# Split-precision output projection, a deeper score ring in the last two attention slots, and moved expert-weight loads

A Trainium2 kernel in raw Bass, reviewed for correctness before it was run.

## The reference

~~~python
import numpy as np
import jax
import jax.numpy as jnp
def _softmax(x, axis=-1):
    return jax.nn.softmax(x, axis=axis)
def _gelu(x):
    return jax.nn.gelu(x, approximate=True)
def _silu(x):
    return jax.nn.silu(x)
def _sigmoid(x):
    return jax.nn.sigmoid(x)
def _layernorm(x, axis=-1, eps=1e-05):
    m = jnp.mean(x, axis=axis, keepdims=True)
    v = jnp.var(x, axis=axis, keepdims=True)
    return (x - m) / jnp.sqrt(v + eps)
def _scatter_add(tgt, idx, src, axis=0):
    return tgt.at[idx].add(src)
def _segment_sum(src, seg, n):
    return jax.ops.segment_sum(src, seg, n)
kernel_name = 'mk_prb_d1_jaxref_r4_5b9f2b'
def setup_inputs(seed: int=0):
    np.random.seed(seed)
    _w = jnp.asarray
    def _L0_attn_setup():
        import jax, jax.numpy as jnp
        import numpy as np
        HIDDEN = 256
        HEADS = 16
        HEAD_DIM = HIDDEN // HEADS
        SCALE = HEAD_DIM ** (-0.5)
        key = jax.random.key(seed)
        ks = jax.random.split(key, 9)
        init = 1.0 / np.sqrt(HIDDEN)
        hidden_states = jax.random.normal(ks[0], (8, 256, HIDDEN), dtype=jnp.float32)
        def lin(k):
            kw, kb = jax.random.split(k)
            W = jax.random.uniform(kw, (HIDDEN, HIDDEN), jnp.float32, -init, init)
            b = jax.random.uniform(kb, (HIDDEN,), jnp.float32, -init, init)
            return (W, b)
        Wq, bq = lin(ks[1])
        Wk, bk = lin(ks[2])
        Wv, bv = lin(ks[3])
        Wo, bo = lin(ks[4])
        return {'hidden_states': hidden_states, 'Wq': Wq, 'bq': bq, 'Wk': Wk, 'bk': bk, 'Wv': Wv, 'bv': bv, 'Wo': Wo, 'bo': bo}
    _L0_attn_in = _L0_attn_setup()
    def _L0_ffn_setup():
        import jax, jax.numpy as jnp
        import numpy as np
        import math
        GOLDEN_CENTER = 1.0 / math.e
        GOLDEN_LOWER = 0.5 - math.log(4.0 / 3.0)
        GOLDEN_UPPER = 0.5
        B, T, D = (4, 512, 256)
        E = 8
        I = 1024 // (E // 2)
        def _routing_weights(x, Wr, temperature):
            inh = jax.nn.sigmoid(x @ Wr / temperature)
            in_zone = (inh >= GOLDEN_LOWER) & (inh <= GOLDEN_UPPER)
            dist = jnp.abs(inh - GOLDEN_CENTER)
            w = jnp.exp(-dist / 0.1) * in_zone.astype(x.dtype)
            wsum = w.sum(axis=-1, keepdims=True)
            no_expert = wsum < 1e-08
            fb = jnp.exp(-dist / 0.3)
            _, top2 = jax.lax.top_k(fb, 2)
            fb_mask = jax.nn.one_hot(top2, E, dtype=x.dtype).sum(axis=-2)
            fb_w = fb * fb_mask
            fb_w = fb_w / jnp.clip(fb_w.sum(axis=-1, keepdims=True), 1e-08)
            w = jnp.where(no_expert, fb_w, w)
            wsum = w.sum(axis=-1, keepdims=True)
            return w / jnp.clip(wsum, 1e-08)
        key = jax.random.key(seed)
        k = jax.random.split(key, 6)
        s_d = 1.0 / math.sqrt(D)
        s_i = 1.0 / math.sqrt(I)
        return {'x': jax.random.normal(k[0], (B, T, D), jnp.float32), 'Wg': jax.random.normal(k[1], (E, D, I), jnp.float32) * s_d, 'Wu': jax.random.normal(k[2], (E, D, I), jnp.float32) * s_d, 'Wd': jax.random.normal(k[3], (E, I, D), jnp.float32) * s_i, 'Wr': jax.random.normal(k[4], (D, E), jnp.float32) * s_d, 'temperature': jnp.ones((1,), jnp.float32)}
    _L0_ffn_in = _L0_ffn_setup()
    _d = {'L0_attn_hidden_states': _L0_attn_in['hidden_states'], 'L0_attn_Wq': _L0_attn_in['Wq'], 'L0_attn_bq': _L0_attn_in['bq'], 'L0_attn_Wk': _L0_attn_in['Wk'], 'L0_attn_bk': _L0_attn_in['bk'], 'L0_attn_Wv': _L0_attn_in['Wv'], 'L0_attn_bv': _L0_attn_in['bv'], 'L0_attn_Wo': _L0_attn_in['Wo'], 'L0_attn_bo': _L0_attn_in['bo'], 'L0_ffn_Wg': _L0_ffn_in['Wg'], 'L0_ffn_Wu': _L0_ffn_in['Wu'], 'L0_ffn_Wd': _L0_ffn_in['Wd'], 'L0_ffn_Wr': _L0_ffn_in['Wr'], 'L0_ffn_temperature': _L0_ffn_in['temperature']}
    _x0 = _d['L0_attn_hidden_states']
    _d['L0_attn_hidden_states'] = jax.random.normal(jax.random.fold_in(jax.random.key(seed), 1), (2, 4096, 256), dtype=_x0.dtype)
    del _x0
    return _d
def reference(L0_attn_hidden_states, L0_attn_Wq, L0_attn_bq, L0_attn_Wk, L0_attn_bk, L0_attn_Wv, L0_attn_bv, L0_attn_Wo, L0_attn_bo, L0_ffn_Wg, L0_ffn_Wu, L0_ffn_Wd, L0_ffn_Wr, L0_ffn_temperature):
    def _L0_attn_ref(hidden_states, Wq, bq, Wk, bk, Wv, bv, Wo, bo):
        import jax, jax.numpy as jnp
        import numpy as np
        HIDDEN = 256
        HEADS = 16
        HEAD_DIM = HIDDEN // HEADS
        SCALE = HEAD_DIM ** (-0.5)
        b, s, d = hidden_states.shape
        q = (hidden_states @ Wq.T + bq).reshape(b, s, HEADS, HEAD_DIM)
        k = (hidden_states @ Wk.T + bk).reshape(b, s, HEADS, HEAD_DIM)
        v = (hidden_states @ Wv.T + bv).reshape(b, s, HEADS, HEAD_DIM)
        q = q * SCALE
        scores = jnp.einsum('bqhd,bkhd->bhqk', q, k)
        probs = jax.nn.softmax(scores.astype(jnp.float32), axis=-1).astype(scores.dtype)
        out = jnp.einsum('bhqk,bkhd->bqhd', probs, v).reshape(b, s, d)
        return out @ Wo.T + bo
    def _L0_ffn_ref(x, Wg, Wu, Wd, Wr, temperature):
        import jax, jax.numpy as jnp
        import numpy as np
        import math
        GOLDEN_CENTER = 1.0 / math.e
        GOLDEN_LOWER = 0.5 - math.log(4.0 / 3.0)
        GOLDEN_UPPER = 0.5
        B, T, D = (4, 512, 256)
        E = 8
        I = 1024 // (E // 2)
        def _routing_weights(x, Wr, temperature):
            inh = jax.nn.sigmoid(x @ Wr / temperature)
            in_zone = (inh >= GOLDEN_LOWER) & (inh <= GOLDEN_UPPER)
            dist = jnp.abs(inh - GOLDEN_CENTER)
            w = jnp.exp(-dist / 0.1) * in_zone.astype(x.dtype)
            wsum = w.sum(axis=-1, keepdims=True)
            no_expert = wsum < 1e-08
            fb = jnp.exp(-dist / 0.3)
            _, top2 = jax.lax.top_k(fb, 2)
            fb_mask = jax.nn.one_hot(top2, E, dtype=x.dtype).sum(axis=-2)
            fb_w = fb * fb_mask
            fb_w = fb_w / jnp.clip(fb_w.sum(axis=-1, keepdims=True), 1e-08)
            w = jnp.where(no_expert, fb_w, w)
            wsum = w.sum(axis=-1, keepdims=True)
            return w / jnp.clip(wsum, 1e-08)
        weights = _routing_weights(x, Wr, temperature)
        gate = jnp.einsum('btd,edi->beti', x, Wg)
        up = jnp.einsum('btd,edi->beti', x, Wu)
        h = jax.nn.silu(gate) * up
        e_out = jnp.einsum('beti,eid->betd', h, Wd)
        out = jnp.einsum('bte,betd->btd', weights, e_out)
        return out
    x = L0_attn_hidden_states
    xn = _layernorm(x, axis=-1)
    x = x + _L0_attn_ref(xn, L0_attn_Wq, L0_attn_bq, L0_attn_Wk, L0_attn_bk, L0_attn_Wv, L0_attn_bv, L0_attn_Wo, L0_attn_bo) + _L0_ffn_ref(xn, L0_ffn_Wg, L0_ffn_Wu, L0_ffn_Wd, L0_ffn_Wr, L0_ffn_temperature)
    return x
_drawn_inputs = setup_inputs
def setup_inputs(seed=0):
    import zlib
    import numpy as np
    out = dict(_drawn_inputs(seed))
    spreads = {}
    factors = {'L0_attn_Wq': 8.0,
     'L0_attn_bq': 8.0,
     'L0_attn_Wk': 8.0,
     'L0_attn_bk': 64.0,
     'L0_attn_Wv': 6.714,
     'L0_attn_bv': 2.761,
     'L0_attn_bo': 3.59}
    for name, (base, spread) in spreads.items():
        noise = np.random.default_rng([zlib.crc32(name.encode()), seed]).standard_normal(out[name].shape)
        drawn = base * np.exp(spread * noise) if base else spread * noise
        out[name] = jnp.asarray(drawn.astype(out[name].dtype))
    for name, factor in factors.items():
        out[name] = (out[name] * factor).astype(out[name].dtype)
    return out
~~~

## The kernel before

This version passed the check below.

Parts that the change does not touch are left out, as marked.

~~~python
import concourse.bass as bass
from concourse import mybir
from contextlib import ExitStack
F32 = mybir.dt.float32
BF16 = mybir.dt.bfloat16
F32R = mybir.dt.float32r
ALU = mybir.AluOpType
ACT = mybir.ActivationFunctionType
AX = mybir.AxisListType
P = 128
B, S, D = 2, 4096, 256
H, HD = 16, 16
E, FI = 8, 256
TOK = B * S
KC = D // P
GT = 512
NG = TOK // GT
TPG = GT // P
NT = TOK // P
HEADS = B * H
QB = S // GT
KB = S // P
QUAD = 4
QUADS = KB // QUAD
MAXW = 1024
MAXU = S // MAXW
UNITS = TPG * MAXU
PAIRS = ((0, 0), (0, 1), (1, 0), (1, 1), (0, 2), (2, 0))
ROWS = len(PAIRS) * HD
ROWSM = ROWS + 2
VC = 32
PRING = 2 * QUAD
SCALE = HD ** -0.5
EPS = 1e-5
CENTER, LOWER, UPPER = 0.36787944117144233, 0.5 - 0.28768207245178085, 0.5
TINY = 1e-8
DMA = 16
def tools(nc, ctx):
    def sb(name, shape, dt):
        return ctx.enter_context(nc.sbuf_tensor(name, shape, dt))
    def pb(name, shape, dt):
        return ctx.enter_context(nc.psum_tensor(name, shape, dt))
    def sem(name):
        return ctx.enter_context(nc.semaphore(name))
    return sb, pb, sem
def wait_alone(engine, sem, value, passed):
    engine.wait_ge(sem, value)
    engine.sem_inc(passed, 1)
def product(nc, out, lhs, rhs, low_low=False):
    terms = [(a, b) for k in range(len(lhs)) for a, b in ((0, 0), (0, 1), (1, 0)) + (((1, 1),) if low_low else ())]
    terms = [(k, a, b) for k in range(len(lhs)) for a, b in terms[:len(terms) // len(lhs)]]
    for n, (k, a, b) in enumerate(terms):
        last = nc.tensor.matmul(out, lhs[k][a], rhs[k][b], start=(n == 0), stop=(n == len(terms) - 1))
    return last
def setup_phase(nc, a, c):
    with ExitStack() as ctx:
        sb, pb, sem = tools(nc, ctx)
        wnat = sb("wnat", [P, 4, KC, D], F32)
        raw = [sb(f"raw{n}", [P, E, KC, FI], F32) for n in range(3)]
        wr = sb("wr", [P, KC, E], F32)
        bq, temp = sb("bq", [P, KC], F32), sb("temp", [P, 1], F32)
        psT = [pb(f"psT{i}", [P, 512], F32) for i in range(2)]
        s_w = sem("w_loaded")
        s_raw = [sem(f"experts_loaded{n}") for n in range(3)]
        s_zero = sem("zeroed")
        s_id = sem("identity_ready")
        s_const = sem("constants_ready")
        s_t = sem("weight_transposed")
        s_high = sem("high_ready")
        s_low = sem("low_ready")
        s_ehigh = sem("expert_high_ready")
        s_small = sem("small_loaded")
        block = ctx.enter_context(nc.Block())
        experts = ("Wg", "Wu", "Wd")
        def load_experts(engine, n):
            engine.dma_start(raw[n][:, :, :, :], a[experts[n]].rearrange("e (c p) i -> p e c i", p=P)).then_inc(s_raw[n], DMA)
        @block.sync
        def _(sp):
            for n, name in enumerate(("Wq", "Wk", "Wv", "Wo")):
                sp.dma_start(wnat[:, n, :, :], a[name].rearrange("(c p) i -> p c i", p=P)).then_inc(s_w, DMA)
            sp.dma_start(bq[:, :], a["bq"].rearrange("(c p) -> p c", p=P), allow_slow_non_contiguous=True).then_inc(s_small, DMA)
            sp.dma_start(c.bk[:, :], a["bk"].rearrange("(c p) -> p c", p=P), allow_slow_non_contiguous=True).then_inc(s_small, DMA)
            sp.dma_start(c.bv[:, :], a["bv"].partition_broadcast(P)).then_inc(s_small, DMA)
            sp.dma_start(c.bo[:, :], a["bo"].partition_broadcast(P)).then_inc(s_small, DMA)
            sp.dma_start(temp[:, :], a["temperature"].partition_broadcast(P)).then_inc(s_small, DMA)
            sp.dma_start(wr[:, :, :], a["Wr"].rearrange("(c p) e -> p c e", p=P)).then_inc(s_small, DMA)
        @block.gpsimd
        def _(pool):
            nc.gpsimd.memset(c.ident[:, :], 0.0).then_inc(s_zero, 1)
            nc.gpsimd.memset(c.before[:, :, :], 1.0).then_inc(s_zero, 1)
            pool.wait_ge(s_zero, 2)
            nc.gpsimd.affine_select(out=c.ident[:, :], in_=c.ident[:, :], compare_op=ALU.not_equal, fill=1.0,
                                    base=0, pattern=[[-1, P]], channel_multiplier=1).then_inc(s_id, 1)
            nc.gpsimd.affine_select(out=c.before[:, :, :], in_=c.before[:, :, :], compare_op=ALU.is_gt, fill=0.0,
                                    base=0, pattern=[[1, E], [-1, E]], channel_multiplier=0).then_inc(s_id, 1)
            pool.wait_ge(s_ehigh, 3 * 2)
            nc.gpsimd.tensor_tensor(c.experts[1][:, 2, E - 2:, :, :], raw[2][:, E - 2:, :, :], c.experts[0][:, 2, E - 2:, :, :], ALU.subtract).then_inc(s_id, 1)
        @block.tensor
        def _(pe):
            pe.wait_ge(s_id, 1)
            pe.wait_ge(s_w, 4 * DMA)
            for n in range(4):
                for i in range(KC):
                    u = KC * n + i
                    if u >= 2:
                        pe.wait_ge(s_low, u - 1)
                    for o in range(KC):
                        last = nc.tensor.transpose(psT[u % 2][:, o * P:(o + 1) * P], wnat[:, n, o, i * P:(i + 1) * P], c.ident[:, :])
                    last.then_inc(s_t, 1)
        @block.scalar
        def _(act):
            for n in range(3):
                load_experts(act, n)
            for u in range(3 * KC):
                act.wait_ge(s_t, u + 1)
                nc.scalar.activation(c.wT[u // KC][0][:, u % KC, :], psT[u % 2][:, 0:D], ACT.Identity).then_inc(s_high, 1)
            for n in range(3):
                act.wait_ge(s_raw[n], DMA)
                for e0 in (0, E // 2):
                    nc.scalar.activation(c.experts[0][:, n, e0:e0 + E // 2, :, :], raw[n][:, e0:e0 + E // 2, :, :], ACT.Identity).then_inc(s_ehigh, 1)
        @block.vector
        def _(dve):
            for n in range(3):
                for i in range(KC):
                    u = KC * n + i
                    dve.wait_ge(s_high, u + 1)
                    nc.vector.tensor_tensor(c.wT[n][1][:, i, :], psT[u % 2][:, 0:D], c.wT[n][0][:, i, :], ALU.subtract).then_inc(s_low, 1)
            for i in range(KC):
                u = KC * 3 + i
                dve.wait_ge(s_t, u + 1)
                nc.vector.tensor_copy(c.woT[:, i, :], psT[u % 2][:, 0:D]).then_inc(s_low, 1)
            dve.wait_ge(s_id, 1)
            nc.vector.tensor_copy(c.identb[:, :], c.ident[:, :]).then_inc(s_const, 1)
            nc.vector.memset(c.eps[:, :], EPS).then_inc(s_const, 1)
            dve.wait_ge(s_small, 6 * DMA)
            nc.vector.tensor_scalar(c.bqs[:, :], bq[:, :], SCALE, None, ALU.mult).then_inc(s_const, 1)
            nc.vector.reciprocal(c.rtemp[:, :], temp[:, :]).then_inc(s_const, 1)
            nc.vector.tensor_copy(c.wr[0][:, :, :], wr[:, :, :]).then_inc(s_const, 1)
            dve.wait_ge(s_const, 5)
            nc.vector.tensor_tensor(c.wr[1][:, :, :], wr[:, :, :], c.wr[0][:, :, :], ALU.subtract).then_inc(s_const, 1)
            for n in range(3):
                for half, e0 in enumerate((0, E // 2)):
                    e1 = E - 2 if n == 2 and e0 else e0 + E // 2
                    dve.wait_ge(s_ehigh, 2 * n + half + 1)
                    nc.vector.tensor_tensor(c.experts[1][:, n, e0:e1, :, :], raw[n][:, e0:e1, :, :], c.experts[0][:, n, e0:e1, :, :],
                                            ALU.subtract).then_inc(s_const, 1)
MISC = (("x", 0, "dve"), ("x", 1, "dve"), ("route", 0, "dve"), ("q", 0, "act"), ("q", 1, "act"),
        ("k", 0, "act"), ("k", 1, "act"), ("v", 0, "dve"), ("v", 1, "dve"))
MISC_AFTER = {1: (0, 1), 2: (2,), 3: (3, 4), 5: (5, 6), 7: (7, 8)}
MISC_ACT = sum(m[2] == "act" for m in MISC)
MISC_DVE = len(MISC) - MISC_ACT
SPLITS = 2 * KC
LINKS = 25
def emptied(n):
    return sum(m[2] == MISC[n][2] for m in MISC[:n + 1])
def token_phase(nc, a, c):
    with ExitStack() as ctx:
# ... lines 158 to 207 left out
        block = ctx.enter_context(nc.Block())
        def rolled(engine, before, body):
            before()
            with engine.Fori(0, NG // 2 - 1) as gg:
# ... lines 212 to 218 left out
        def _(sp):
            def load(g, par):
                sp.dma_start(x_in[par][:, :, :], tokens_of(a["x"], g)).then_inc(x_loaded[par], DMA)
            def store_parts(g):
                for u in range(SPLITS):
                    w, half = divmod(u, KC)
                    wait_alone(sp, parts_ready, g * SPLITS + u + 1 + 2, passed)
                    sp.dma_start(c.parts_d[w, :, half * P:(half + 1) * P, bass.ds(g * GT, GT)].rearrange("r p t -> p r t"),
                                 part[u % 2][:, :, :]).then_inc(parts_stored[u % 2], DMA)
            def store_v(g):
                for i in range(2):
                    wait_alone(sp, misc_dve, g * MISC_DVE + emptied(len(MISC) - 2 + i), passed)
                    sp.dma_start(c.v_d[bass.ds(g * GT + 2 * i * P, 2 * P), :].rearrange("(t p) d -> p t d", p=P),
                                 v_sb[i][:, :, :]).then_inc(v_stored[i], DMA)
            def before():
# ... lines 234 to 240 left out
                store_v(0)
            def body(g, par, last, more):
                if more:
                    sp.wait_ge(xn_done, g + 1)
                    wait_alone(sp, base_init, g + 1, passed)
                    load(g + 2, par)
                if not last:
                    store_parts(g + 1)
                    store_v(g + 1)
                wait_alone(sp, down_used, (g + 1) * E * 2 + 2, passed)
                sp.dma_start(tokens_of(c.base_d, g), base[par][:, :, :]).then_inc(base_stored[par], DMA)
            rolled(sp, before, body)
# ... lines 253 to 261 left out
        def _(pe):
            def misc_unit(g, par, n, first):
                kind, i, _ = MISC[n]
                if n >= 2:
                    prev = n - 2
                    pe.wait_ge(misc_act if MISC[prev][2] == "act" else misc_dve,
                               g * (MISC_ACT if MISC[prev][2] == "act" else MISC_DVE) + emptied(prev))
                elif not first:
# ... lines 270 to 302 left out
            def before():
                for n in range(len(MISC)):
                    misc_unit(0, 0, n, True)
            def body(g, par, last, more):
                for e in range(E):
                    gate_up(g, par, e)
# ... lines 309 to 316 left out
        def _(act):
# ... lines 318 to 320 left out
            def misc_unit(g, par, n):
                kind, i, _ = MISC[n]
                if kind == "route":
                    act.wait_ge(misc_dve, g * MISC_DVE + emptied(n))
                    nc.scalar.activation(rt[:, 1, :, :], rt[:, 0, :, :], ACT.Exp, scale=-1.0).then_inc(exp_given, 1)
                    act.wait_ge(dist_ready, g + 1)
                    nc.scalar.activation(rt[:, 6, :, :], rt[:, 5, :, :], ACT.Exp, scale=-1.0 / 0.1).then_inc(exp_given, 1)
                    nc.scalar.activation(rt[:, 7, :, :], rt[:, 5, :, :], ACT.Exp, scale=-1.0 / 0.3).then_inc(exp_given, 1)
                    return
                if kind == "v":
# ... lines 331 to 333 left out
                if kind == "x":
                    nc.scalar.activation(xT[par][0][:, i, :], bank[:, :], ACT.Identity).then_inc(xh_ready, 1)
                    return
                u = (0 if kind == "q" else KC) + i
# ... lines 338 to 343 left out
            def before():
                root(0)
                for n in range(len(MISC)):
                    misc_unit(0, 0, n)
            def body(g, par, last, more):
                for e in range(E):
                    for half in range(KC):
                        act.wait_ge(gu_full, (g * E + e) * KC + half + 1)
                        nc.scalar.activation(gated[half][:, :], gate[half][:, :], ACT.Silu).then_inc(silu_done, 1)
                    for half in range(KC):
                        act.wait_ge(hid_ready, (g * E + e) * KC + half + 1 + 2)
                        nc.scalar.activation(hid[e % 2][0][:, half, :], hraw[half][:, :], ACT.Identity).then_inc(hh_ready, 1)
                    if not last:
                        if e == 0:
# ... lines 358 to 361 left out
        @block.gpsimd
        def _(pool):
            def base_start(g, par):
                pool.wait_ge(x_loaded[par], (g // 2 + 1) * DMA)
                pool.wait_ge(base_stored[par], (g // 2 + 1) * DMA)
                for t in range(TPG):
                    ins = nc.gpsimd.tensor_tensor(base[par][:, t, :], x_in[par][:, t, :], c.bo[:, :], ALU.add)
                ins.then_inc(base_init, 1)
            def misc_unit(g, n):
                kind, i, _ = MISC[n]
                if kind in ("q", "k"):
                    u = (0 if kind == "q" else KC) + i
                    wait_alone(pool, rest_ready, g * SPLITS + u + 1 + 2, passed)
                    nc.gpsimd.tensor_copy(part[u % 2][:, 1, :], rest[u % 2][:, :]).then_inc(second_ready, 1)
                    pool.wait_ge(second_ready, g * SPLITS + u + 1)
                    nc.gpsimd.tensor_tensor(part[u % 2][:, 2, :], rest[u % 2][:, :], part[u % 2][:, 1, :],
                                            ALU.subtract).then_inc(parts_ready, 1)
            def before():
                pool.sem_inc(parts_ready, 2)
                pool.sem_inc(hl_ready, 2)
                base_start(0, 0)
                for n in range(len(MISC)):
                    misc_unit(0, n)
            def body(g, par, last, more):
                for e in range(E):
                    for half in range(KC):
                        pool.wait_ge(hh_ready, (g * E + e) * KC + half + 1)
                        nc.gpsimd.tensor_tensor(hid[e % 2][1][:, half, :], hraw[half][:, :], hid[e % 2][0][:, half, :],
                                                ALU.subtract).then_inc(hl_ready, 1)
                    if not last:
                        if e == 0:
# ... lines 393 to 397 left out
        def _(dve):
# ... lines 399 to 401 left out
            def norm(g, par, first):
# ... lines 403 to 405 left out
                ins.then_inc(vchain, 1)
                wait_alone(dve, vchain, g * LINKS + 1, passed)
                for t in range(TPG):
                    ins = nc.vector.bn_aggr(mv[:, t, :], stats[:, t, :])
# ... lines 410 to 465 left out
            def misc_unit(g, par, n):
                kind, i, _ = MISC[n]
                if kind == "x":
                    dve.wait_ge(xh_ready, g * KC + i + 1)
                    nc.vector.tensor_tensor(xT[par][1][:, i, :], misc[(par * len(MISC) + n) % 2][:, :], xT[par][0][:, i, :],
                                            ALU.subtract).then_inc(misc_dve, 1)
                elif kind == "route":
                    w, rtotal, over, link, count = route(g, par, n)
# ... lines 474 to 476 left out
                elif kind in ("q", "k"):
# ... lines 478 to 480 left out
                    nc.vector.tensor_tensor(rest[u % 2][:, :], full[u % 2][:, :], part[u % 2][:, 0, :],
                                            ALU.subtract).then_inc(rest_ready, 1)
                elif kind == "v":
                    dve.wait_ge(misc_full, g * len(MISC) + n + 1)
# ... lines 485 to 500 left out
            def before():
# ... lines 502 to 505 left out
                for n in range(len(MISC)):
                    misc_unit(0, 0, n)
            def body(g, par, last, more):
                for e in range(E):
                    for half in range(KC):
# ... lines 511 to 522 left out
def attention_phase(nc, a, c):
    with ExitStack() as ctx:
        sb, pb, sem = tools(nc, ctx)
        RING = 2
# ... lines 527 to 550 left out
        st_full = sem("st_full")
        exp_done = sem("exp_done")
        pv_done = sem("pv_done")
        pv_read = sem("pv_read")
# ... lines 555 to 557 left out
        vt_ready = sem("vt_ready")
        passed = sem("passed_a")
        max_chain = sem("max_chain")
        out_chain = sem("out_chain")
        LOADS = 2 * len(PAIRS)
        LEAD = 2
        OUT_AT = 5
        block = ctx.enter_context(nc.Block())
        def rolled(engine, slot):
            slot(0, 0, 0, False, True, True)
            with engine.Fori(1, QB) as qb:
                slot(0, qb, 0, True, True, True)
            with engine.Fori(0, HEADS // 2 - 1) as i:
                with engine.Fori(0, QB) as qb:
                    slot(2 * i + 1, qb, 1, True, True, True)
                with engine.Fori(0, QB) as qb:
                    slot(2 * i + 2, qb, 0, True, True, True)
            with engine.Fori(0, QB - LEAD) as qb:
                slot(HEADS - 1, qb, 1, True, True, True)
            slot(HEADS - 1, QB - 2, 1, True, True, False)
            slot(HEADS - 1, QB - 1, 1, True, False, False)
        def ring(stage):
            return (stage % RING) * S
        @block.sync
        def _(sp):
            def load(n):
                h, tok = n % H, (n // H) * S
                for w, dst in ((0, qr), (1, kr)):
                    for i, pair in enumerate(PAIRS):
                        sp.dma_start(dst[i * HD:(i + 1) * HD, bass.ds(ring(n), S)],
                                     c.parts_d[w, pair[w], bass.ds(h * HD, HD), bass.ds(tok, S)]).then_inc(loaded, DMA)
            load(0)
            sp.dma_start(v_all[:, :, :], c.v_d.rearrange("(t p) d -> p t d", p=P)).then_inc(v_loaded, DMA)
            sp.wait_ge(loaded, LOADS * DMA)
            load(1)
            with sp.Fori(RING, HEADS) as n:
                wait_alone(sp, loaded, n * LOADS * DMA, passed)
                wait_alone(sp, st_full, (n - RING + 1) * QB * KB, passed)
                load(n)
        @block.gpsimd
        def _(pool):
            def v_of(n, k0, k1):
                return v_all[:, bass.ds((n // H) * KB + k0, k1 - k0), bass.ds((n % H) * HD, HD)]
            def tail(n):
                nc.gpsimd.tensor_copy(vtail[:, :, 0:HD], v_of(n, KB - QUAD, KB)).then_inc(vt_ready, 1)
            def main(n, par):
                nc.gpsimd.tensor_copy(vst[par][:, :, 0:HD], v_of(n, 0, KB - QUAD)).then_inc(v_ready, 1)
            for v in (vst[0], vst[1], vtail):
                nc.gpsimd.memset(v[:, :, HD:HD + 1], 1.0).then_inc(v_cols, 1)
                nc.gpsimd.memset(v[:, :, HD + 1:VC], 0.0).then_inc(v_cols, 1)
            pool.wait_ge(v_loaded, DMA)
            main(0, 0)
            tail(0)
            main(1, 1)
            def stage(n, par):
                wait_alone(pool, pv_done, n * QB * QUADS + 2, passed)
                tail(n)
                main(n + 1, 1 - par)
            with pool.Fori(0, HEADS // 2 - 1) as i:
                stage(2 * i + 1, 1)
                stage(2 * i + 2, 0)
            pool.wait_ge(pv_done, (HEADS - 1) * QB * QUADS + 2)
            tail(HEADS - 1)
        @block.tensor
        def _(pe):
            def max_unit(n, u):
                t, k = divmod(u, MAXU)
                stage, qb = n // QB, n % QB
                pe.wait_ge(sc_read, n * UNITS + u + 1)
                for j in range(MAXW // GT):
                    last = nc.tensor.matmul(sc[u % 2][:, j * GT:(j + 1) * GT],
                                            qr[0:ROWS, bass.ds(ring(stage) + qb * GT + t * P, P)],
                                            kr[0:ROWS, bass.ds(ring(stage) + k * MAXW + j * GT, GT)], start=True, stop=True)
                last.then_inc(sc_full, 1)
            def max_rows(n):
                pe.wait_ge(max_chain, 3 * n + 3)
                for t in range(TPG):
                    last = nc.tensor.matmul(post[ROWS:ROWSM, t * P:(t + 1) * P], nmp[:, t, :], c.identb[:, :], start=True, stop=True)
                last.then_inc(mt_full, 1)
            def scores(stage, qb, kb):
                n = (stage * QB + qb) * KB + kb
                pe.wait_ge(exp_done, n + 1)
                nc.tensor.matmul(st[kb % 2][:, :], kr[0:ROWSM, bass.ds(ring(stage) + kb * P, P)],
                                 qr[0:ROWSM, bass.ds(ring(stage) + qb * GT, GT)], start=True, stop=True).then_inc(st_full, 1)
            def times_v(quad, v, exps):
                pe.wait_ge(exp_done, exps + 2)
                for j in range(QUAD):
                    last = nc.tensor.matmul(pv[VC * j:VC * (j + 1), :], v[:, j, :], pr[:, (quad % 2) * QUAD + j, :],
                                            start=(quad == 0), stop=(quad == QUADS - 1))
                last.then_inc(pv_done, 1)
            def out_back(s):
                pe.wait_ge(pv_read, s + 1)
                for t in range(TPG):
                    last = nc.tensor.transpose(post[:, t * P:(t + 1) * P], oT[:, t * P:(t + 1) * P], c.ident[:, :])
                last.then_inc(o_full, 1)
            pe.sem_inc(pv_done, 2)
            pe.wait_ge(v_cols, 6)
            pe.wait_ge(ones_set, 1)
            pe.wait_ge(loaded, LOADS * DMA)
            for n in range(LEAD):
                for u in range(UNITS):
                    max_unit(n, u)
            max_rows(0)
            def slot(stage, qb, par, pending_out, pending_max, maxima):
                s = stage * QB + qb
                pe.wait_ge(m_rows, s + 1)
                if maxima:
                    pe.wait_ge(loaded, ((s + LEAD) // QB + 1) * LOADS * DMA)
                for quad in range(QUADS):
                    scores(stage, qb, 4 * quad)
                    scores(stage, qb, 4 * quad + 1)
                    if maxima:
                        max_unit(s + LEAD, 2 * quad)
                        max_unit(s + LEAD, 2 * quad + 1)
                    scores(stage, qb, 4 * quad + 2)
                    scores(stage, qb, 4 * quad + 3)
                    if quad == 0 and pending_out:
                        pe.wait_ge(vt_ready, (s - 1) // QB + 1)
                        times_v(QUADS - 1, vtail, s * KB)
                    if quad == 1:
                        pe.wait_ge(v_ready, stage + 1)
                        if pending_out:
                            pe.wait_ge(pv_read, s)
                    if quad:
                        times_v(quad - 1, vst[par][:, (quad - 1) * QUAD:quad * QUAD, :], s * KB + quad * QUAD)
                    if quad == 2 and pending_out:
                        out_back(s - 1)
                    if quad == 4 and pending_max:
                        if pending_out:
                            pe.wait_ge(o_read, s)
                        max_rows(s + 1)
            rolled(pe, slot)
            pe.wait_ge(vt_ready, HEADS)
            times_v(QUADS - 1, vtail, HEADS * QB * KB)
            pe.wait_ge(o_read, HEADS * QB - 1)
            out_back(HEADS * QB - 1)
        @block.scalar
        def _(act):
            act.sem_inc(exp_done, 2)
            def sums_read(s):
                act.wait_ge(pv_done, (s + 1) * QUADS + 2)
                nc.scalar.activation(oT[:, :], pv[:, :], ACT.Identity).then_inc(pv_read, 1)
            def rows_kept(n):
                act.wait_ge(mt_full, n + 1)
                nc.scalar.activation(qr[ROWS:ROWSM, bass.ds(ring(n // QB) + (n % QB) * GT, GT)],
                                     post[ROWS:ROWSM, :], ACT.Identity).then_inc(m_rows, 1)
            rows_kept(0)
            def slot(stage, qb, par, pending_out, pending_max, maxima):
                s = stage * QB + qb
                for kb in range(KB):
                    if kb % QUAD == 0:
                        act.wait_ge(pv_done, s * QUADS + kb // QUAD + 1)
                    act.wait_ge(st_full, s * KB + kb + 1)
                    nc.scalar.activation(pr[:, kb % PRING, :], st[kb % 2][:, :], ACT.Exp).then_inc(exp_done, 1)
                    if kb == QUAD - 1 and pending_out:
                        sums_read(s - 1)
                    if kb == 6 * QUAD - 1 and pending_max:
                        rows_kept(s + 1)
            rolled(act, slot)
            sums_read(HEADS * QB - 1)
        @block.vector
        def _(dve):
            dve.sem_inc(sc_read, 2)
            dve.sem_inc(out_chain, 1)
            nc.vector.memset(kr[ROWS:ROWSM, :], 1.0).then_inc(ones_set, 1)
            def max_unit(n, u):
                dve.wait_ge(sc_full, n * UNITS + u + 1)
                nc.vector.reduce_max(mx[:, bass.ds(n % 2, 1), u // MAXU, u % MAXU:u % MAXU + 1], sc[u % 2][:, :], AX.X).then_inc(sc_read, 1)
            def negated(n):
                dve.wait_ge(sc_read, (n + 1) * UNITS + 2)
                nc.vector.tensor_reduce(nm[:, :], mx[:, bass.ds(n % 2, 1), :, :], AX.X, ALU.max, negate=True).then_inc(max_chain, 1)
            def high_part(n):
                dve.wait_ge(max_chain, 3 * n + 1)
# ... lines 731 to 733 left out
            def low_part(n):
                dve.wait_ge(max_chain, 3 * n + 2)
                nc.vector.tensor_tensor(nmp[:, :, 1], nm[:, :], nmp[:, :, 0], ALU.subtract).then_inc(max_chain, 1)
            def added(s):
                dve.wait_ge(out_chain, 2 * s + 1)
# ... lines 739 to 750 left out
            for n in range(LEAD):
                for u in range(UNITS):
                    max_unit(n, u)
                if n < LEAD - 1:
                    negated(n)
                    high_part(n)
                    low_part(n)
            def slot(stage, qb, par, pending_out, pending_max, maxima):
                s = stage * QB + qb
                for u in range(UNITS):
                    if maxima:
                        max_unit(s + LEAD, u)
                    if pending_max:
                        if u == 0:
# ... lines 765 to 775 left out
                            kept(s - 1)
            rolled(dve, slot)
            for last_step in (added, inverted, kept):
                last_step(HEADS * QB - 1)
def output_phase(nc, a, c):
    with ExitStack() as ctx:
        sb, pb, sem = tools(nc, ctx)
        base = [sb(f"o_base{i}", [P, TPG, D], F32) for i in range(2)]
        att = [sb(f"att{i}", [P, TPG, D], F32) for i in range(2)]
        attT = [sb(f"attT{i}", [P, KC, GT], F32) for i in range(2)]
        tp = [[pb(f"tp{i}{k}", [P, GT], F32) for k in range(KC)] for i in range(2)]
        ob = [[pb(f"ob{i}{k}", [P, 2, D], F32) for k in range(2)] for i in range(2)]
        passed = sem("passed_o")
        base_in = [sem(f"base_in{i}") for i in range(2)]
        stored = [sem(f"stored{i}") for i in range(2)]
        att_ready = sem("att_ready")
        tp_full = sem("tp_full")
        attT_ready = sem("attT_ready")
        ob_full = sem("ob_full")
        sum_ready = sem("sum_ready")
        block = ctx.enter_context(nc.Block())
        def tokens_of(dram, g):
            return dram[bass.ds(g * GT, GT), :].rearrange("(t p) d -> p t d", p=P)
        def rolled(engine, body):
            with engine.Fori(0, NG // 2 - 1) as gg:
                body(2 * gg, 0, True)
                body(2 * gg + 1, 1, True)
# ... lines 803 to 805 left out
        def _(sp):
            def load(g, par):
                wait_alone(sp, stored[par], (g // 2 + 1) * DMA, passed)
                sp.dma_start(base[par][:, :, :], tokens_of(c.base_d, g)).then_inc(base_in[par], DMA)
            def body(g, par, more):
                if more:
                    load(g + 1, 1 - par)
                wait_alone(sp, sum_ready, g + 1 + 2, passed)
                sp.dma_start(tokens_of(a["out"], g), base[par][:, :, :]).then_inc(stored[par], DMA)
            sp.sem_inc(stored[0], DMA)
            sp.sem_inc(stored[1], DMA)
            load(0, 0)
            rolled(sp, body)
            for i in range(2):
                sp.wait_ge(stored[i], (NG // 2 + 1) * DMA)
        @block.gpsimd
        def _(pool):
            def body(g, par, more):
                wait_alone(pool, attT_ready, g * KC + 2, passed)
                nc.gpsimd.tensor_copy(att[par][:, :, :], c.attn[:, bass.ds(g * TPG, TPG), :]).then_inc(att_ready, 1)
            rolled(pool, body)
        @block.tensor
        def _(pe):
            def turn(g, par):
                pe.wait_ge(att_ready, g + 1)
                for k in range(KC):
                    pe.wait_ge(attT_ready, g * KC + k + 1)
                    for t in range(TPG):
                        last = nc.tensor.transpose(tp[par][k][:, t * P:(t + 1) * P], att[par][:, t, k * P:(k + 1) * P], c.ident[:, :])
                    last.then_inc(tp_full, 1)
            def body(g, par, more):
                if more:
                    turn(g + 1, 1 - par)
                pe.wait_ge(attT_ready, g * KC + KC + 4)
                pe.wait_ge(sum_ready, g + 1)
                for t in range(TPG):
                    for k in range(KC):
                        last = nc.tensor.matmul(ob[par][t // 2][:, t % 2, :], attT[par][:, k, t * P:(t + 1) * P], c.woT[:, k, :],
                                                start=(k == 0), stop=(k == KC - 1))
                last.then_inc(ob_full, 1)
            turn(0, 0)
            rolled(pe, body)
        @block.scalar
        def _(act):
            def body(g, par, more):
                for k in range(KC):
                    act.wait_ge(tp_full, g * KC + k + 1)
                    if k == 0:
                        act.wait_ge(sum_ready, g + 1)
                    nc.scalar.activation(attT[par][:, k, :], tp[par][k][:, :], ACT.Identity).then_inc(attT_ready, 1)
            act.sem_inc(attT_ready, 4)
            rolled(act, body)
        @block.vector
        def _(dve):
            def body(g, par, more):
                dve.wait_ge(ob_full, g + 1)
                dve.wait_ge(base_in[par], (g // 2 + 1) * DMA)
                for i in range(2):
                    ins = nc.vector.tensor_tensor(base[par][:, 2 * i:2 * i + 2, :], ob[par][i][:, :, :], base[par][:, 2 * i:2 * i + 2, :], ALU.add)
                ins.then_inc(sum_ready, 1)
            dve.sem_inc(sum_ready, 2)
            rolled(dve, body)
class Kept:
    pass
def layer(nc, x, Wq, bq, Wk, bk, Wv, bv, Wo, bo, Wg, Wu, Wd, Wr, temperature, out):
    a = {"x": x.rearrange("b s d -> (b s) d"), "Wq": Wq, "bq": bq, "Wk": Wk, "bk": bk, "Wv": Wv, "bv": bv, "Wo": Wo, "bo": bo,
         "Wg": Wg, "Wu": Wu, "Wd": Wd, "Wr": Wr, "temperature": temperature, "out": out.rearrange("b s d -> (b s) d")}
    c = Kept()
    c.parts_d = nc.dram_tensor("parts_d", (2, 3, D, TOK), BF16, kind="Internal").ap()
    c.base_d = nc.dram_tensor("base_d", (TOK, D), F32, kind="Internal").ap()
    c.v_d = nc.dram_tensor("v_d", (TOK, D), F32, kind="Internal").ap()
    with ExitStack() as ctx:
        sb, _, _ = tools(nc, ctx)
        c.ident = sb("ident", [P, P], F32)
        c.identb = sb("identb", [P, P], BF16)
        c.woT = sb("woT", [P, KC, D], F32)
        with ExitStack() as early_ctx:
            sb, _, _ = tools(nc, early_ctx)
            c.experts = [sb(f"experts{hl}", [P, 3, E, KC, FI], F32R) for hl in range(2)]
            c.wT = [[sb(f"wT{n}{hl}", [P, KC, D], F32R) for hl in range(2)] for n in range(3)]
            c.wr = [sb(f"wr{hl}", [P, KC, E], F32R) for hl in range(2)]
            c.before = sb("before", [P, E, E], F32)
            c.bk, c.bqs = (sb(n, [P, KC], F32) for n in ("bk", "bqs"))
            c.bv, c.bo = sb("bv", [P, D], F32), sb("bo", [P, D], F32)
            c.rtemp, c.eps = (sb(n, [P, 1], F32) for n in ("rtemp", "eps"))
            setup_phase(nc, a, c)
            token_phase(nc, a, c)
        c.attn = ctx.enter_context(nc.sbuf_tensor("attn", [P, NT, D], F32))
        attention_phase(nc, a, c)
        output_phase(nc, a, c)
_INS = ["L0_attn_hidden_states", "L0_attn_Wq", "L0_attn_bq", "L0_attn_Wk", "L0_attn_bk", "L0_attn_Wv", "L0_attn_bv", "L0_attn_Wo",
        "L0_attn_bo", "L0_ffn_Wg", "L0_ffn_Wu", "L0_ffn_Wd", "L0_ffn_Wr", "L0_ffn_temperature"]
def kernel(**inputs):
# ... lines 899 to 903 left out
    for name in _INS:
        arr = _np.ascontiguousarray(inputs[name])
        arrays[f"in_{name}"] = arr
        args.append(nc.dram_tensor(f"in_{name}", arr.shape, mybir.dt.from_np(arr.dtype), kind="ExternalInput").ap())
    args.append(nc.dram_tensor("out_0", (B, S, D), F32, kind="ExternalOutput").ap())
    layer(nc, *args)
    return _run(nc, [arrays], core_ids=[0]).results[0]["out_0"]
~~~

## The change

The output projection stops using plain F32 matmuls. It uses the same three-term F32R high/low product as the other projections, with `Wo` split during setup and the transposed attention rows split by ScalarE and VectorE. In the last two attention slots the row-maximum work that uses the two `sc` PSUM tensors is over, so they join `st` as score buffers and TensorE can run four score blocks ahead instead of two. The three expert-weight loads move from the ScalarE queue to the sync queue, so ScalarE starts on the weight transposes at once.

~~~diff
--- before.py
+++ after.py
@@ -70,11 +70,8 @@
         s_low = sem("low_ready")
         s_ehigh = sem("expert_high_ready")
         s_small = sem("small_loaded")
         block = ctx.enter_context(nc.Block())
-        experts = ("Wg", "Wu", "Wd")
-        def load_experts(engine, n):
-            engine.dma_start(raw[n][:, :, :, :], a[experts[n]].rearrange("e (c p) i -> p e c i", p=P)).then_inc(s_raw[n], DMA)
         @block.sync
         def _(sp):
             for n, name in enumerate(("Wq", "Wk", "Wv", "Wo")):
                 sp.dma_start(wnat[:, n, :, :], a[name].rearrange("(c p) i -> p c i", p=P)).then_inc(s_w, DMA)
@@ -83,8 +80,10 @@
             sp.dma_start(c.bv[:, :], a["bv"].partition_broadcast(P)).then_inc(s_small, DMA)
             sp.dma_start(c.bo[:, :], a["bo"].partition_broadcast(P)).then_inc(s_small, DMA)
             sp.dma_start(temp[:, :], a["temperature"].partition_broadcast(P)).then_inc(s_small, DMA)
             sp.dma_start(wr[:, :, :], a["Wr"].rearrange("(c p) e -> p c e", p=P)).then_inc(s_small, DMA)
+            for n, name in enumerate(("Wg", "Wu", "Wd")):
+                sp.dma_start(raw[n][:, :, :, :], a[name].rearrange("e (c p) i -> p e c i", p=P)).then_inc(s_raw[n], DMA)
         @block.gpsimd
         def _(pool):
             nc.gpsimd.memset(c.ident[:, :], 0.0).then_inc(s_zero, 1)
             nc.gpsimd.memset(c.before[:, :, :], 1.0).then_inc(s_zero, 1)
@@ -108,28 +107,22 @@
                         last = nc.tensor.transpose(psT[u % 2][:, o * P:(o + 1) * P], wnat[:, n, o, i * P:(i + 1) * P], c.ident[:, :])
                     last.then_inc(s_t, 1)
         @block.scalar
         def _(act):
-            for n in range(3):
-                load_experts(act, n)
-            for u in range(3 * KC):
+            for u in range(4 * KC):
                 act.wait_ge(s_t, u + 1)
                 nc.scalar.activation(c.wT[u // KC][0][:, u % KC, :], psT[u % 2][:, 0:D], ACT.Identity).then_inc(s_high, 1)
             for n in range(3):
                 act.wait_ge(s_raw[n], DMA)
                 for e0 in (0, E // 2):
                     nc.scalar.activation(c.experts[0][:, n, e0:e0 + E // 2, :, :], raw[n][:, e0:e0 + E // 2, :, :], ACT.Identity).then_inc(s_ehigh, 1)
         @block.vector
         def _(dve):
-            for n in range(3):
+            for n in range(4):
                 for i in range(KC):
                     u = KC * n + i
                     dve.wait_ge(s_high, u + 1)
                     nc.vector.tensor_tensor(c.wT[n][1][:, i, :], psT[u % 2][:, 0:D], c.wT[n][0][:, i, :], ALU.subtract).then_inc(s_low, 1)
-            for i in range(KC):
-                u = KC * 3 + i
-                dve.wait_ge(s_t, u + 1)
-                nc.vector.tensor_copy(c.woT[:, i, :], psT[u % 2][:, 0:D]).then_inc(s_low, 1)
             dve.wait_ge(s_id, 1)
             nc.vector.tensor_copy(c.identb[:, :], c.ident[:, :]).then_inc(s_const, 1)
             nc.vector.memset(c.eps[:, :], EPS).then_inc(s_const, 1)
             dve.wait_ge(s_small, 6 * DMA)
@@ -575,8 +568,10 @@
             with engine.Fori(0, QB - LEAD) as qb:
                 slot(HEADS - 1, qb, 1, True, True, True)
             slot(HEADS - 1, QB - 2, 1, True, True, False)
             slot(HEADS - 1, QB - 1, 1, True, False, False)
+        def score_bank(kb, maxima):
+            return st[kb % 2][:, :] if maxima or kb % 4 < 2 else sc[kb % 2][:, 0:GT]
         def ring(stage):
             return (stage % RING) * S
         @block.sync
         def _(sp):
@@ -633,12 +628,19 @@
                 pe.wait_ge(max_chain, 3 * n + 3)
                 for t in range(TPG):
                     last = nc.tensor.matmul(post[ROWS:ROWSM, t * P:(t + 1) * P], nmp[:, t, :], c.identb[:, :], start=True, stop=True)
                 last.then_inc(mt_full, 1)
-            def scores(stage, qb, kb):
+            def scores(stage, qb, kb, maxima):
                 n = (stage * QB + qb) * KB + kb
-                pe.wait_ge(exp_done, n + 1)
-                nc.tensor.matmul(st[kb % 2][:, :], kr[0:ROWSM, bass.ds(ring(stage) + kb * P, P)],
+                if maxima:
+                    pe.wait_ge(exp_done, n + 1)
+                elif qb == QB - LEAD and kb < 2:
+                    pe.wait_ge(exp_done, n + 1)
+                elif qb == QB - LEAD and kb < 4:
+                    pe.wait_ge(sc_read, HEADS * QB * UNITS + 2)
+                else:
+                    pe.wait_ge(exp_done, n - 1)
+                nc.tensor.matmul(score_bank(kb, maxima), kr[0:ROWSM, bass.ds(ring(stage) + kb * P, P)],
                                  qr[0:ROWSM, bass.ds(ring(stage) + qb * GT, GT)], start=True, stop=True).then_inc(st_full, 1)
             def times_v(quad, v, exps):
                 pe.wait_ge(exp_done, exps + 2)
                 for j in range(QUAD):
@@ -663,15 +665,15 @@
                 pe.wait_ge(m_rows, s + 1)
                 if maxima:
                     pe.wait_ge(loaded, ((s + LEAD) // QB + 1) * LOADS * DMA)
                 for quad in range(QUADS):
-                    scores(stage, qb, 4 * quad)
-                    scores(stage, qb, 4 * quad + 1)
+                    scores(stage, qb, 4 * quad, maxima)
+                    scores(stage, qb, 4 * quad + 1, maxima)
                     if maxima:
                         max_unit(s + LEAD, 2 * quad)
                         max_unit(s + LEAD, 2 * quad + 1)
-                    scores(stage, qb, 4 * quad + 2)
-                    scores(stage, qb, 4 * quad + 3)
+                    scores(stage, qb, 4 * quad + 2, maxima)
+                    scores(stage, qb, 4 * quad + 3, maxima)
                     if quad == 0 and pending_out:
                         pe.wait_ge(vt_ready, (s - 1) // QB + 1)
                         times_v(QUADS - 1, vtail, s * KB)
                     if quad == 1:
@@ -707,9 +709,9 @@
                 for kb in range(KB):
                     if kb % QUAD == 0:
                         act.wait_ge(pv_done, s * QUADS + kb // QUAD + 1)
                     act.wait_ge(st_full, s * KB + kb + 1)
-                    nc.scalar.activation(pr[:, kb % PRING, :], st[kb % 2][:, :], ACT.Exp).then_inc(exp_done, 1)
+                    nc.scalar.activation(pr[:, kb % PRING, :], score_bank(kb, maxima), ACT.Exp).then_inc(exp_done, 1)
                     if kb == QUAD - 1 and pending_out:
                         sums_read(s - 1)
                     if kb == 6 * QUAD - 1 and pending_max:
                         rows_kept(s + 1)
@@ -781,17 +783,18 @@
     with ExitStack() as ctx:
         sb, pb, sem = tools(nc, ctx)
         base = [sb(f"o_base{i}", [P, TPG, D], F32) for i in range(2)]
         att = [sb(f"att{i}", [P, TPG, D], F32) for i in range(2)]
-        attT = [sb(f"attT{i}", [P, KC, GT], F32) for i in range(2)]
+        attT = [[sb(f"attT{i}{hl}", [P, KC, GT], F32R) for hl in range(2)] for i in range(2)]
         tp = [[pb(f"tp{i}{k}", [P, GT], F32) for k in range(KC)] for i in range(2)]
         ob = [[pb(f"ob{i}{k}", [P, 2, D], F32) for k in range(2)] for i in range(2)]
         passed = sem("passed_o")
         base_in = [sem(f"base_in{i}") for i in range(2)]
         stored = [sem(f"stored{i}") for i in range(2)]
         att_ready = sem("att_ready")
         tp_full = sem("tp_full")
-        attT_ready = sem("attT_ready")
+        high_ready = sem("attT_high_ready")
+        low_ready = sem("attT_low_ready")
         ob_full = sem("ob_full")
         sum_ready = sem("sum_ready")
         block = ctx.enter_context(nc.Block())
         def tokens_of(dram, g):
@@ -820,29 +823,28 @@
                 sp.wait_ge(stored[i], (NG // 2 + 1) * DMA)
         @block.gpsimd
         def _(pool):
             def body(g, par, more):
-                wait_alone(pool, attT_ready, g * KC + 2, passed)
+                wait_alone(pool, high_ready, g * KC + 2, passed)
                 nc.gpsimd.tensor_copy(att[par][:, :, :], c.attn[:, bass.ds(g * TPG, TPG), :]).then_inc(att_ready, 1)
             rolled(pool, body)
         @block.tensor
         def _(pe):
             def turn(g, par):
                 pe.wait_ge(att_ready, g + 1)
                 for k in range(KC):
-                    pe.wait_ge(attT_ready, g * KC + k + 1)
+                    pe.wait_ge(low_ready, g * KC + k + 1)
                     for t in range(TPG):
                         last = nc.tensor.transpose(tp[par][k][:, t * P:(t + 1) * P], att[par][:, t, k * P:(k + 1) * P], c.ident[:, :])
                     last.then_inc(tp_full, 1)
             def body(g, par, more):
                 if more:
                     turn(g + 1, 1 - par)
-                pe.wait_ge(attT_ready, g * KC + KC + 4)
+                pe.wait_ge(low_ready, g * KC + KC + 4)
                 pe.wait_ge(sum_ready, g + 1)
                 for t in range(TPG):
-                    for k in range(KC):
-                        last = nc.tensor.matmul(ob[par][t // 2][:, t % 2, :], attT[par][:, k, t * P:(t + 1) * P], c.woT[:, k, :],
-                                                start=(k == 0), stop=(k == KC - 1))
+                    last = product(nc, ob[par][t // 2][:, t % 2, :], [[v[:, k, t * P:(t + 1) * P] for v in attT[par]] for k in range(KC)],
+                                   [[v[:, k, :] for v in c.woT] for k in range(KC)])
                 last.then_inc(ob_full, 1)
             turn(0, 0)
             rolled(pe, body)
         @block.scalar
@@ -851,20 +853,30 @@
                 for k in range(KC):
                     act.wait_ge(tp_full, g * KC + k + 1)
                     if k == 0:
                         act.wait_ge(sum_ready, g + 1)
-                    nc.scalar.activation(attT[par][:, k, :], tp[par][k][:, :], ACT.Identity).then_inc(attT_ready, 1)
-            act.sem_inc(attT_ready, 4)
+                    nc.scalar.activation(attT[par][0][:, k, :], tp[par][k][:, :], ACT.Identity).then_inc(high_ready, 1)
+            act.sem_inc(high_ready, 4)
             rolled(act, body)
         @block.vector
         def _(dve):
+            def low(g, par):
+                dve.wait_ge(sum_ready, g + 1)
+                for k in range(KC):
+                    dve.wait_ge(high_ready, g * KC + k + 1 + 4)
+                    nc.vector.tensor_tensor(attT[par][1][:, k, :], tp[par][k][:, :], attT[par][0][:, k, :],
+                                            ALU.subtract).then_inc(low_ready, 1)
             def body(g, par, more):
+                if more:
+                    low(g + 1, 1 - par)
                 dve.wait_ge(ob_full, g + 1)
                 dve.wait_ge(base_in[par], (g // 2 + 1) * DMA)
                 for i in range(2):
                     ins = nc.vector.tensor_tensor(base[par][:, 2 * i:2 * i + 2, :], ob[par][i][:, :, :], base[par][:, 2 * i:2 * i + 2, :], ALU.add)
                 ins.then_inc(sum_ready, 1)
             dve.sem_inc(sum_ready, 2)
+            dve.sem_inc(low_ready, 4)
+            low(0, 0)
             rolled(dve, body)
 class Kept:
     pass
 def layer(nc, x, Wq, bq, Wk, bk, Wv, bv, Wo, bo, Wg, Wu, Wd, Wr, temperature, out):
@@ -877,13 +889,13 @@
     with ExitStack() as ctx:
         sb, _, _ = tools(nc, ctx)
         c.ident = sb("ident", [P, P], F32)
         c.identb = sb("identb", [P, P], BF16)
-        c.woT = sb("woT", [P, KC, D], F32)
+        c.woT = [sb(f"woT{hl}", [P, KC, D], F32R) for hl in range(2)]
         with ExitStack() as early_ctx:
             sb, _, _ = tools(nc, early_ctx)
             c.experts = [sb(f"experts{hl}", [P, 3, E, KC, FI], F32R) for hl in range(2)]
-            c.wT = [[sb(f"wT{n}{hl}", [P, KC, D], F32R) for hl in range(2)] for n in range(3)]
+            c.wT = [[sb(f"wT{n}{hl}", [P, KC, D], F32R) for hl in range(2)] for n in range(3)] + [c.woT]
             c.wr = [sb(f"wr{hl}", [P, KC, E], F32R) for hl in range(2)]
             c.before = sb("before", [P, E, E], F32)
             c.bk, c.bqs = (sb(n, [P, KC], F32) for n in ("bk", "bqs"))
             c.bv, c.bo = sb("bv", [P, D], F32), sb("bo", [P, D], F32)
~~~

## The check

The check is the build for the chip, then a run in the instruction-level simulator with its race detector on. The run must end, and the outputs must be finite and agree with the reference within bounds. The ways it can end:

A. it passes
B. a data race: two accesses to the same memory (SBUF, PSUM or DRAM) that nothing orders, a PSUM bank conflict among them
C. a semaphore race: a wait that different increments can meet, or an increment or clear that is not ordered with a wait and can change what the wait sees
D. deadlock or hang: instructions wait on each other for ever, whether the build finds the cycle, the simulator stops, or the run times out
E. NaN or inf turns up in an output or on the way
F. wrong values: finite, but they differ from the reference by more than the check allows
G. a read of memory that was never written or still holds another tile's data, or an access out of bounds
H. the build refuses the kernel: no space, an operand or instruction that the hardware rules do not allow, or a check of the builder such as low-precision accumulation
I. the chip stops the program with an error

## The review, before the run

**Score ring in the last two slots (s = 254 and 255): the riskiest part.**
- `score_bank` cycles st0, st1, sc0, sc1 when `maxima` is false. TensorE and ScalarE call it with the same `kb` and `maxima`.
- `exp_done` starts at 2. `wait_ge(exp_done, n - 1)` therefore means n-3 exps are done, the last being n-4. That is the previous user of the bank in a ring of four.
- Entry, slot 254, kb 0 and 1: the previous user of st is n-2, a two-deep slot. The code keeps `n + 1` there, which covers n-2.
- Entry, kb 2 and 3: sc was last read by `reduce_max`. Units total 32·8·16 = 4096 and `sc_read` starts at 2, so `HEADS * QB * UNITS + 2` = 4098 means every unit has been read. VectorE reaches 4098 in slot 253, needing only what TensorE issues up to slot 253, so there is no cycle.
- kb 4 onward in slot 254, and all of slot 255: n-4 lands on the same bank, also across the slot boundary (kb 28 to kb 0, kb 30 to kb 2).
- `qb == QB - LEAD` is evaluated only when `maxima` is false, where `qb` is a Python integer.
- `sc[..][:, 0:GT]` is 512 F32, one bank. VectorE no longer touches sc in these slots.
- The `pr` ring, `pv` and `post` keep their own waits (`pv_done`, `exps + 2`, `pv_read`, `m_rows`, `o_read`). None of them relied on the tighter score wait.

**Output phase semaphores.** `high_ready` and `low_ready` start at 4 and gain 2 per group; `sum_ready` starts at 2.
- tp reuse: `turn(g)` waits `low_ready >= 2g+k+1`, so unit 2g+k-4 is done, which is (g-2, k). VectorE's `low` follows ScalarE's read through `high_ready`, so both readers are covered.
- ScalarE and VectorE read the same tp bank only one after the other. The Trainium skill's PSUM page makes even two simultaneous reads a collision, and `wait_ge(high_ready, g * KC + k + 1 + 4)` closes that.
- attT reuse: ScalarE's k = 0 wait `sum_ready >= g+1` means group g-2 is summed. That follows its matmuls and `low(g-2)`. VectorE's half has the same wait.
- Matmul g waits `low_ready >= 2g+6`, so both low halves, and hence both high halves, are ready. For g = 15 that is 36 = 4 + 32.
- ob reuse: `sum_ready >= g+1`, unchanged.
- att reuse by GpSimd: `high_ready >= 2g+2` means group g-2 has been evacuated, as before.

**Liveness.** `low(g+1)` precedes sum g on VectorE. It needs `turn(g+1)`, which TensorE issues before matmul g and which needs `low(g-1)` and, through `att_ready`, GpSimd's copy for g+1, itself waiting on the high parts of g-1. It also needs ScalarE's high of g+1, which needs sum g-1, already issued. At start, `turn(1)` needs at most 4, which the credit supplies. The last body skips `low`. No cycle.

**PSUM groups.** Each `product` finishes its six matmuls before the other half of the bank opens with start, so no open group loses its bits. tp and ob take 4 + 4 banks.

**Setup.** ScalarE and VectorE now both run 8 units, and `s_low` still reaches 8. TensorE's `wait_ge(s_low, u - 1)` covers both readers of psT. `c.wT[3]` is `c.woT`, allocated outside the early scope, so it survives to the output phase. Each expert load keeps its own semaphore, and ScalarE waits for it before reading.

**Space.** woT grows by 2 KiB per partition. Setup comes to about 171 KiB and attention to about 180 KiB at a guess, against the roughly 208 KiB usable that the Trainium skill's SBUF page gives. The token phase is partly hidden; an estimate from visible shapes leaves several KiB.

**Numerics and dtypes.** The same F32R split and `product` already serve other projections. Only the low·low term is dropped, far below the error that matters. The operand shapes ([128,128] by [128,256]) and the tp-minus-high subtraction follow patterns already in the kernel.

Least trust: the hand-over of sc from maxima to scores at slot 254, kb 2 and 3. The numbers close it.

A 89%, B 4%, C 1%, D 2%, E 0.5%, F 1%, G 0.5%, H 1.5%, I 0.5%

Forecast: A.

## The result

The version passed the check.

## Which parts matter

Each of these was run through the same check:

- the change without its part at lines 637 to 711 (from `def scores(stage, qb, kb):`) of the kernel before: passed the check

## Why

The full change passed. It also passed with the part from `def scores(stage, qb, kb):` to the ScalarE `Exp` taken out. That second run has the setup and output changes without the deeper score ring, so those pass on their own. No run shows the ring without the other two parts. The slips named below were not run; they follow from the code.

**Entry into the ring, st banks.** `exp_done` starts at 2, so `pe.wait_ge(exp_done, n - 1)` means the exps up to n-4 are done. That is right only once four banks rotate. In slot 254, kb 0 and 1, the last users of `st[0]` and `st[1]` are blocks n-2 of the two-deep slot 253. The branch `elif qb == QB - LEAD and kb < 2:` keeps `n + 1`, which covers n-2. With `n - 1` there, TensorE could overwrite scores that ScalarE had not yet read.

**Entry, sc banks.** At kb 2 and 3 of slot 254 the last readers of `sc` are VectorE's `reduce_max` for units 14 and 15 of row set 255, written by TensorE in slot 253. No `exp_done` value that TensorE could wait for at that point speaks of them. `m_rows` does not either: 255 of it needs row set 254's maxima and early units of row set 255, not units 14 and 15. The ordering is `pe.wait_ge(sc_read, HEADS * QB * UNITS + 2)`, that is 32·8·16 + 2 = 4098, against a start of 2 and 4096 reductions. A value two lower would have left the last two reductions unordered against the new scores.

**Steady state.** From kb 4 of slot 254, n-4 names the same bank, also across the slot boundary: kb 28 to 0 and kb 30 to 2, since KB = 32 is a multiple of 4. Both engines pick the bank with `score_bank(kb, maxima)`. `times_v` keeps its own `pe.wait_ge(exp_done, exps + 2)`, so the looser score wait takes nothing from `pr`.

**tp, two readers.** ScalarE copies `tp` and then VectorE subtracts from it. `dve.wait_ge(high_ready, g * KC + k + 1 + 4)` is exact against the credit of 4, so the two never read one bank together. TensorE refills on `low_ready`, where 2g+k+1 means unit (g-2, k) has been subtracted. Matmul g-2, which stands before `turn(g)` on TensorE, has by then also waited for both lows of g-2, so this order is held twice.

**attT, two halves.** Matmul g waits `pe.wait_ge(low_ready, g * KC + KC + 4)`. Each low follows its high, so one semaphore covers both halves. Reuse waits on `sum_ready >= g + 1`: with the credit of 2, sum g-2 is done, and it follows matmul g-2 through `ob_full`.

**No cycle.** On TensorE, `turn(g + 1, 1 - par)` precedes matmul g. On VectorE, `low(g + 1, 1 - par)` precedes sum g. That `low` needs `turn(g + 1)` and ScalarE's high part, which wait on `low` and sum of g-1 and, through `att_ready`, on GpSimd's copy for g+1, itself waiting on the high parts of g-1. If `low(g + 1)` needed sum g, which stands after it on VectorE, the engine would wait on itself.

**Setup.** `c.woT` joins `c.wT` as entry 3 but is allocated outside `early_ctx`, so it outlives the token phase. TensorE's `pe.wait_ge(s_low, u - 1)` follows both readers of unit u-2, the last user of `psT[u % 2]`; in units 6 and 7 ScalarE now reads before VectorE, as in the others.

The evidence leaves open the accuracy margin of the split projection, the space left in the phases whose declarations are left out, and whether any part of the change saves time.

## On a chip

The Trainium skill's PSUM page says that two engines on one bank and quadrant at once raise an error and corrupt data; the `high_ready` and `low_ready` waits on `tp` and the `sc_read` wait at the hand-over of `sc` keep those accesses apart by order rather than by timing. Nothing shown tells whether F32R rounding on a chip equals the simulator's, and the split projection's accuracy depends on that rounding. No chip run is shown.

## The review in hindsight

The forecast was right. The deciding step was treating the entry to the four-bank ring apart from its steady state: "the previous user of st is n-2, a two-deep slot", then 4098 for the sc banks, then the bank check across the slot boundary. It also followed `low(g+1)` ahead of sum g on VectorE instead of checking only the counts.

Two small flaws. "None of them relied on the tighter score wait" is stated without working it out. The review names `exps + 2` but does not count it; `pe.wait_ge(exp_done, exps + 2)` in `times_v` shows it for the reads of `pr`. And "attention to about 180 KiB" is a guess, and about 10 KiB too low, since part of that phase's declarations is left out. Neither touched the outcome.

## What to carry to other kernels

When a buffer ring gets deeper part-way through a kernel, check the first lap by itself: each bank's last user may belong to the old ring or to another engine, and the steady-state wait may not cover it. When a PSUM tile gains a second reader on another engine, order the two reads and make the writer wait on the later one. Count each semaphore from its starting credit to its final value.
